# A change to a kernel

A Trainium2 kernel in raw Bass. Each change is traced through the code before it is run; then its result is given, and at the end why.

## The inputs

From the reference program:

~~~python
kernel_name = 'mk_recurrent_d1_jaxref_r8_4da4af'
~~~

The reference program's inputs, by name, type and shape:

~~~text
L0_attn_x: float32 [8, 512, 128]
L0_attn_Wkqv: float32 [4, 128, 384]
L0_attn_Wm1: float32 [4, 128, 256]
L0_attn_bm1: float32 [4, 256]
L0_attn_Wm2: float32 [4, 128, 128]
L0_attn_bm2: float32 [4, 128]
L0_attn_gn_g: float32 [4, 128]
L0_attn_gn_b: float32 [4, 128]
L0_attn_Wf1: float32 [4, 128, 256]
L0_attn_bf1: float32 [4, 256]
L0_attn_Wf2: float32 [4, 256, 128]
L0_attn_bf2: float32 [4, 128]
L0_attn_ln_g: float32 [4, 128]
L0_attn_ln_b: float32 [4, 128]
L0_ffn_gate_w: float32 [128, 8]
L0_ffn_w1: float32 [8, 128, 512]
L0_ffn_b1: float32 [8, 512]
L0_ffn_w2: float32 [8, 512, 128]
L0_ffn_b2: float32 [8, 128]
~~~

## The kernel

This version passes the check below. Parts that the changes do not touch are left out, as marked.

~~~python
import concourse.bass as bass
from concourse import mybir
from contextlib import ExitStack
def retention_moe_kernel(nc, x, Wkqv, Wm1, bm1, Wm2, bm2, gn_g, gn_b, Wf1, bf1, Wf2, bf2, ln_g, ln_b,
                         gate_w, w1, b1, w2, b2, row_floor, out):
    f32 = mybir.dt.float32
    i32 = mybir.dt.int32
    u32 = mybir.dt.uint32
    ALU = mybir.AluOpType
    ACT = mybir.ActivationFunctionType
    AX = mybir.AxisListType.X
    B, S, D = x.shape
    L = Wkqv.shape[0]
    E, FF = w1.shape[0], w1.shape[2]
    P = 128
    C = S // P
    KF = FF // P
    NT = B * C
    TOK = B * S
    SLOT_TILES = (TOK + E * (P - 1)) // P
    H1 = D + 1
    ROW = D + 2
    EPS = 1e-5
    TILE_LAG = 3
    TURN_TILES = SLOT_TILES // (L - 1)
    TILES = SLOT_TILES + TILE_LAG
    assert D == P and SLOT_TILES % (L - 1) == 0 and KF == C and TURN_TILES == 13
    x_slots = nc.dram_tensor("x_slots", [TILES * P, ROW], f32, kind="Internal").ap()
    y_rows = nc.dram_tensor("y_rows", [TOK + TILES * P, D], f32, kind="Internal").ap()
    ctx = ExitStack()
    with ctx:
        def sb(name, shape, dt=f32):
            return ctx.enter_context(nc.sbuf_tensor(name, shape, dt))
        def sem(name):
            return ctx.enter_context(nc.semaphore(name))
        pair = ctx.enter_context(nc.psum_tensor("pair", [P, 2, 512], f32))
        bank = {k: ctx.enter_context(nc.psum_tensor(f"bank{k}", [P, 512], f32)) for k in range(2, 8)}
        x_sb = sb("x_sb", [P, NT, D])
        xn = sb("xn", [P, NT, ROW])
        htok = sb("htok", [P, NT, H1])
        hT = sb("hT", [P, B, S])
# ... lines 42 to 46 left out
        all_w = sb("all_w", [P, L, 2 * D])
        all_w2 = sb("all_w2", [P, L, D])
        all_f1 = sb("all_f1", [P, L, 2 * D])
# ... lines 50 to 52 left out
        NPAR = 9
        GATE_B, VAL_B, W2_B, GN_G, GN_B, F_B, LN_G, LN_B = 0, 1, 2, 3, 4, 5, 7, 8
        all_par = sb("all_par", [P, L, NPAR])
# ... lines 56 to 63 left out
        ident = sb("ident", [P, P])
        causal = sb("causal", [P, P])
        before = sb("before", [P, P])
# ... lines 67 to 69 left out
        floor_sb = sb("floor_sb", [P, C])
        gate_sb = sb("gate_sb", [P, E])
# ... lines 72 to 103 left out
        NROWS = 10 * L
        R_BM1, R_BM2, R_GG, R_GB, R_BF1, R_BF2, R_LG, R_LB = (L * k for k in (0, 2, 3, 4, 5, 7, 8, 9))
        rows = sb("rows", [NROWS, P])
        rowsT = sb("rowsT", [P, NROWS])
        wkqv_sb = moe_b1[:, 0:3, :].rearrange("p e f -> p (e f)").rearrange("p (l f) -> p l f", l=L)
        wm1_sb = moe_b1[:, 3:5, :].rearrange("p e f -> p (e f)").rearrange("p (l f) -> p l f", l=L)
# ... lines 110 to 112 left out
        TE = NT * E
# ... lines 114 to 143 left out
        h_act = sb("h_act", [P, FF])
        h_T = sb("h_T", [P, FF])
        half_w = sb("half_w", [P, NT])
        y_tok = moe_w1
        sw = xn
        x_in = [sem(f"x_in{b}") for b in range(B)]
        kqv_in, m1_in, rows_in, small_in = sem("kqv_in"), sem("m1_in"), sem("rows_in"), sem("small_in")
        w2_in, f1_in, f2_in, ln_in = sem("w2_in"), sem("f1_in"), sem("f2_in"), sem("ln_in")
        experts_in, bias1_in = sem("experts_in"), sem("bias1_in")
        const_made = sem("const_made")
        fill_made, filled_out = sem("fill_made"), sem("filled_out")
        col_made, ids_made = sem("col_made"), sem("ids_made")
        ln_chain, ln_var, ln_rstd = sem("ln_chain"), sem("ln_var"), sem("ln_rstd")
        ln_shift = sem("ln_shift")
        xn_done, pe_xT, xT_done, pe_gate = sem("xn_done"), sem("pe_xT"), sem("xT_done"), sem("pe_gate")
        pe_wT, wT_done, pe_prod, prod_done = sem("pe_wT"), sem("wT_done"), sem("pe_prod"), sem("prod_done")
        pe_rows, rows_done, par_chain, par_done = sem("pe_rows"), sem("rows_done"), sem("par_chain"), sem("par_done")
        r_step, r_exp, pe_prefix, route_done = sem("r_step"), sem("r_exp"), sem("pe_prefix"), sem("route_done")
        r_shift = sem("r_shift")
        scattered = sem("scattered")
        m_set, w_set, w2_set = sem("m_set"), sem("w_set"), sem("w2_set")
        f1_set, f2_set, ln_set = sem("f1_set"), sem("f2_set"), sem("ln_set")
        pe_S, pe_q, pe_A, pe_u, pe_uT = sem("pe_S"), sem("pe_q"), sem("pe_A"), sem("pe_u"), sem("pe_uT")
# ... lines 167 to 185 left out
        def need(eng, s, v):
            if not isinstance(v, int) or v > 0:
                eng.wait_ge(s, v)
        def alone(eng, s, v):
            eng.wait_ge(s, v)
            if not isinstance(v, int):
                eng.sem_inc(passed, 1)
        def steps(eng, step, turns, width, lag):
            for t in range(width):
                step(0, t)
            with eng.Fori(1, turns) as l:
                for t in range(width):
                    step(l, t)
            for t in range(lag):
                step(turns, t)
        def at(l, t, late, width, count):
            b, l = (t - late) % width, l + (t - late) // width
            if isinstance(l, int) and (l < 0 or l * width + b >= count):
                return None
            return l * width + b, b, l
        LB = L * B
        LAG = 3
        EARLY, LATE, LATER, LAST = range(4)
        TURNS = [[LATE] if t in (0, 3, 5) else [EARLY, LATE] for t in range(B)]
        assert sum(map(len, TURNS)) == TURN_TILES
        def turn(l, t, place):
            if isinstance(l, int) and (l == 0 or l >= L):
                if l == 0 and t == B - 1 and place != EARLY:
                    j = place - LATE
                    return j, TURN_TILES - TILE_LAG + j
                return None
            if place not in TURNS[t]:
                return None
            k = sum(map(len, TURNS[:t])) + TURNS[t].index(place)
            return (l - 1) * TURN_TILES + TILE_LAG + k, k
        def turns_before(l, t, place):
            if isinstance(l, int) and l == 0:
                return max(0, place - LATE) if t == B - 1 else 0
            if isinstance(l, int) and l >= L:
                return TILES
            k = sum(map(len, TURNS[:t])) + sum(p < place for p in TURNS[t])
            return (l - 1) * TURN_TILES + TILE_LAG + k
        def expert(eng, loaded, j, k, behind):
            if behind == TILE_LAG and k >= 2:
                return loaded[k - 2]
            e = eng.value_load(tile_e[0:1, bass.ds(j - behind, 1)], min_val=0, max_val=E - 1)
            if behind == 1:
                loaded[k] = e
            return e
        def first_turns(j):
            return isinstance(j, int) and j < TILE_LAG
        def buffer_of(k):
            return k % 4 if k < 12 else 4
        def used_before(l, k):
            return (l - 1) * (3 if k < 12 else 1) + (k // 4 if k < 12 else 0)
        @block.sync
        def _(sp):
            def load_x(b):
                sp.dma_start(x_sb[:, b * C:(b + 1) * C, :],
                             x[b].rearrange("(c p) d -> p c d", p=P)).then_inc(x_in[b], 16)
            load_x(0)
            load_x(1)
            sp.dma_start(wkqv_sb, Wkqv.rearrange("l p f -> p l f")).then_inc(kqv_in, 16)
            load_x(2)
            sp.dma_start(wm1_sb, Wm1.rearrange("l p f -> p l f")).then_inc(m1_in, 16)
            load_x(3)
            sp.dma_start(all_f1[:, :, :], Wf1.rearrange("l p f -> p l f")).then_inc(f1_in, 16)
            sp.dma_start(gate_sb[:, :], gate_w).then_inc(small_in, 16)
            sp.dma_start(floor_sb[:, :], row_floor).then_inc(small_in, 16)
            for b in range(4, B):
                load_x(b)
            sp.dma_start(all_w2[:, :, :], Wm2.rearrange("l p d -> p l d")).then_inc(w2_in, 16)
            sp.dma_start(all_f2[:, :, :, :].rearrange("p l k d -> p (l k) d"),
                         Wf2.rearrange("l (k p) d -> p (l k) d", p=P)).then_inc(f2_in, 16)
            sp.dma_start(all_lg[:, :, :], ln_g.partition_broadcast(P)).then_inc(ln_in, 16)
            sp.dma_start(all_lb[:, :, :], ln_b.partition_broadcast(P)).then_inc(ln_in, 16)
            sp.wait_ge(fill_made, 2)
            slots = x_slots.rearrange("(t p) w -> p t w", p=P)
            sp.dma_start(slots[:, :, 0:H1],
                         fill.unsqueeze(1).broadcast_to([P, TILES, H1])).then_inc(filled_out, 16)
            with nc.allow_non_contiguous_dma(reason="one word a slot"):
                sp.dma_start(slots[:, :, H1:ROW].rearrange("p t w -> p (t w)"),
                             fill_id[:, :].bitcast(f32)).then_inc(filled_out, 16)
            sp.dma_start(moe_w1[:, :, :], w1.rearrange("e p f -> p e f")).then_inc(experts_in, 16)
            sp.dma_start(moe_w2[:, :, :, :].rearrange("p e k d -> p (e k) d"),
                         w2.rearrange("e (k p) d -> p (e k) d", p=P)).then_inc(experts_in, 16)
            sp.dma_start(moe_b2[:, :, :], b2.partition_broadcast(P)).then_inc(experts_in, 16)
            sp.wait_ge(prod_done, L)
            sp.wait_ge(filled_out, 32)
            sp.dma_start(moe_b1[:, :, :], b1.partition_broadcast(P)).then_inc(bias1_in, 16)
            sp.wait_ge(scattered, 16 * NT)
            def load_tile(j, k):
                if not isinstance(j, int):
                    alone(sp, pe_xt, j - TILE_LAG + 1)
                q = buffer_of(k)
                sp.dma_start(xt[q][:, :], x_slots[bass.ds(j * P, P), :]).then_inc(xt_in[q], 16)
            for j in range(TILE_LAG):
                load_tile(j, TURN_TILES - TILE_LAG + j)
            with nc.allow_non_contiguous_dma(reason="one word a slot"):
                sp.dma_start(slot_ids[:, :].bitcast(f32), slots[:, :, H1:ROW].rearrange("p t w -> p (t w)"))\
                    .then_inc(ids_in, 16)
            with sp.Fori(1, L) as l:
                for k in range(TURN_TILES):
                    load_tile((l - 1) * TURN_TILES + TILE_LAG + k, k)
            for q in range(5):
                sp.wait_ge(yt_out[q], 16 * (1 + used_before(L, q if q < 4 else 12)))
            sp.wait_ge(pe_h, TILES - 1)
            for b in range(B):
                sp.dma_start(y_tok[:, b, :].rearrange("p (c d) -> p c d", c=C),
                             y_rows[b * S:(b + 1) * S, :].rearrange("(c p) d -> p c d", p=P)).then_inc(y_in[b], 16)
            for b in range(B):
                sp.wait_ge(e_o, b + 1)
                sp.dma_start(out[b].rearrange("(c p) d -> p c d", p=P),
                             x_sb[:, b * C:(b + 1) * C, :]).then_inc(out_done, 16)
            sp.wait_ge(out_done, 16 * B)
        @block.gpsimd
        def _(pool):
# ... lines 303 to 313 left out
            pool.iota(fill_id[:, :], pattern=[[P, TILES]], base=TOK, channel_multiplier=1)\
                .then_inc(fill_made, 1)
            pool.memset(xn[:, :, D:H1], 1.0).then_inc(col_made, 1)
            pool.memset(htok[:, :, D:H1], 1.0).then_inc(col_made, 1)
            pool.iota(xn[:, :, H1:ROW].rearrange("p t w -> p (t w)").bitcast(i32), pattern=[[P, NT]],
                      base=0, channel_multiplier=1).then_inc(ids_made, 1)
            pool.iota(iota_e[:, :], pattern=[[1, E]], base=-E, channel_multiplier=0,
                      allow_small_or_imprecise_dtypes=True).then_inc(ids_made, 1)
            pool.iota(tile_at[:, :], pattern=[[1, TILES]], base=0, channel_multiplier=0,
                      allow_small_or_imprecise_dtypes=True).then_inc(ids_made, 1)
            pool.iota(filled[:, :], pattern=[[P, NT]], base=0, channel_multiplier=0,
                      allow_small_or_imprecise_dtypes=True).then_inc(ids_made, 1)
            def ln_pow(k, b):
                pool.wait_ge(ln_var, k + 1)
                pool.tensor_tensor(ln_rs[:, b % 2, :], ln_ve[:, b % 2, :], half_neg[:, :], ALU.pow)\
                    .then_inc(ln_rstd, 1)
# ... lines 330 to 332 left out
            def set_m(l):
                need(pool, pe_q, (l + 1) * B)
                pool.tensor_copy(m_l[:, :], next_m[:, l, :]).then_inc(m_set, 1)
            def set_w(l):
                need(pool, pe_a, l * B)
                need(pool, th_done, l * B)
                need(pool, gg_done, l * B)
                need(pool, act_done, l * B)
                pool.tensor_copy(par[:, GATE_B:VAL_B + 1], all_par[:, l, GATE_B:VAL_B + 1])
                pool.tensor_copy(w_l[:, :], all_w[:, l, :]).then_inc(w_set, 1)
            def set_w2(l):
                need(pool, pe_w2, l * B)
                need(pool, gn_affine, l * B)
                pool.tensor_copy(w2_l[:, :], all_w2[:, l, :])
                pool.tensor_copy(par[:, W2_B:GN_B + 1], all_par[:, l, W2_B:GN_B + 1]).then_inc(w2_set, 1)
            def set_f1(l):
                need(pool, G_done, l * B * 2)
                pool.tensor_copy(par[:, F_B:F_B + 2], all_par[:, l, F_B:F_B + 2])
                pool.tensor_copy(f1_l[:, :], all_f1[:, l, :]).then_inc(f1_set, 1)
            def set_f2(l):
                need(pool, pe_z, l * B)
                pool.tensor_copy(f2_l[:, :, :], all_f2[:, l, :, :]).then_inc(f2_set, 1)
            def set_ln(l):
                need(pool, hT_done, l * B)
                need(pool, htok_done, l * B)
                pool.tensor_copy(par[:, LN_G:LN_B + 1], all_par[:, l, LN_G:LN_B + 1])
                pool.tensor_copy(lg_l[:, :], all_lg[:, l, :])
                pool.tensor_copy(lb_l[:, :], all_lb[:, l, :]).then_inc(ln_set, 1)
            pool.wait_ge(prod_done, L)
            pool.wait_ge(par_done, 1)
            pool.wait_ge(w2_in, 16)
            pool.wait_ge(f1_in, 16)
            pool.wait_ge(f2_in, 16)
            pool.wait_ge(ln_in, 32)
            def scatter(first, last):
                for k in range(first, last):
                    pool.indirect_dma_start(x_slots[:, :], bass.IndirectOffsetOnAxis(ap=pos[:, k:k + 1], axis=0),
                                            xn[:, k, :], None).then_inc(scattered, 16)
            def step(l, t):
                first = isinstance(l, int) and l == 0
                ends = isinstance(l, int) and l == L
                if not ends and t in (1, 2):
                    (set_w2 if t == 1 else set_f2)(l)
                if w := at(l, t, 3, B, LB):
                    n, b, _ = w
                    if b == 0:
                        pool.wait_ge(ln_set, w[2] + 1)
                    pool.wait_ge(z_done, n + 1)
                    pool.tensor_tensor(hg[:, :, :], zhat[:, b % 2, :, :],
                                       lg_l[:, :].unsqueeze(1).broadcast_to([P, C, D]), ALU.mult)\
                        .then_inc(hg_done, 1)
                    pool.wait_ge(hg_done, n + 1)
                    pool.tensor_tensor(htok[:, b * C:(b + 1) * C, 0:D], hg[:, :, :],
                                       lb_l[:, :].unsqueeze(1).broadcast_to([P, C, D]), ALU.add)\
                        .then_inc(htok_done, 1)
                tile_rows(l, t, EARLY)
                if first and t >= 2:
                    if t == 2:
                        pool.wait_ge(route_done, 1)
                        pool.wait_ge(filled_out, 32)
                    scatter(NT * (t - 2) // (B - 2), NT * (t - 1) // (B - 2))
                if not ends and t in (0, 1, 2, B - 1):
                    {0: set_w, 1: set_f1, 2: set_ln, B - 1: set_m}[t](l)
                tile_rows(l, t, LATE)
                if w := at(l, t, 1, B, LB):
                    pool.wait_ge(gn_var, w[0] + 1)
                    pool.tensor_tensor(gn_rs[:, :], gn_ve[:, :], half_neg[:, 0:1], ALU.pow).then_inc(gn_rstd, 1)
                if w := at(l, t, 2, B, LB):
                    ln_pow(w[0] + B, w[1])
                if w := at(l, t, 1, B, LB):
                    n, b, _ = w
                    pool.wait_ge(gn_done, n + 1)
                    pool.tensor_tensor(y_sb[:, :], gn_sb[:, :], hT[:, b, :], ALU.add).then_inc(y_done, 1)
            def tile_rows(l, t, place):
                w = turn(l, t, place)
                if w is None or first_turns(w[0]):
                    return
                j, k = w
                q = buffer_of(k)
                pool.wait_ge(yt_out[q], 16 * (1 + used_before(l, k)))
                pool.tensor_copy(tile_ids[q][:, :], slot_ids[:, bass.ds(j - TILE_LAG, 1)]).then_inc(ids_set, 1)
                alone(pool, ids_set, j - TILE_LAG + 1)
                alone(pool, yt_done, j - TILE_LAG + 1)
                pool.indirect_dma_start(y_rows[:, :], bass.IndirectOffsetOnAxis(ap=tile_ids[q][:, :], axis=0),
                                        yt[q][:, :], None).then_inc(yt_out[q], 16)
# ... lines 418 to 439 left out
            for b in range(B):
                pool.wait_ge(e_s, b + 1)
                pool.tensor_tensor(x_sb[:, b * C:(b + 1) * C, :], x_sb[:, b * C:(b + 1) * C, :],
                                   u_sb[:, :, :] if b % 2 else A_sb[:, :, :], ALU.add).then_inc(e_o, 1)
        @block.scalar
        def _(act):
            for v, r in ((bm1.rearrange("l (k p) -> (l k) p", p=P), R_BM1), (bm2, R_BM2), (gn_g, R_GG),
                         (gn_b, R_GB), (bf1.rearrange("l (k p) -> (l k) p", p=P), R_BF1), (bf2, R_BF2),
                         (ln_g, R_LG), (ln_b, R_LB)):
                act.dma_start(rows[r:r + v.shape[0], :], v).then_inc(rows_in, 16)
            def ln_apply(k, b, dst, src, done):
                act.wait_ge(ln_shift, k + 1)
                for c in range(C):
                    last = act.activation(dst(c), src(c), ACT.Identity, bias=ln_nb[:, b % 2, c:c + 1],
                                          scale=ln_rs[:, b % 2, c:c + 1])
                last.then_inc(done, 1)
            for b in range(B + 1):
                if b < L:
                    act.wait_ge(pe_wT, b + 1)
                    need(act, pe_prod, b - 1)
                    act.activation(wT_sb[b % 2], bank[2 + b % 2][:, 0:3 * D], ACT.Copy).then_inc(wT_done, 1)
                if b < B:
                    ln_apply(b, b, lambda c: xn[:, b * C + c, 0:D], lambda c: x_sb[:, b * C + c, :], xn_done)
                if b:
                    act.wait_ge(pe_xT, b)
                    act.activation(hT[:, b - 1, :], pair[:, (b - 1) % 2, :], ACT.Copy).then_inc(xT_done, 1)
            def tile_in(l, t, place):
                w = turn(l, t, place)
                if w is not None and not (isinstance(w[0], int) and w[0] < 2):
                    act.wait_ge(pe_hT, w[0] - 1)
                    act.activation(h_T[:, :], bank[4][:, :], ACT.Copy).then_inc(hT_copied, 1)
            def tile_gelu(w):
                if w is not None and not (isinstance(w[0], int) and w[0] < 1):
                    act.wait_ge(hb_done, w[0])
                    act.activation(h_act[:, :], h_in[:, :], ACT.Gelu).then_inc(h_done, 1)
            def last_turn(l, t):
                if isinstance(l, int) and (l == 0 or t > 0):
                    return None
                return turn(l, t - 1, LATE) if t else ((l - 1) * TURN_TILES + TILE_LAG - 1, TURN_TILES - 1)
            def step(l, t):
                first = isinstance(l, int) and l == 0
                if w := at(l, t, 0, B, LB):
                    act.wait_ge(pe_q, w[0] + 1)
                    act.activation(q_sb[:, :], pair[:, 0, :], ACT.Copy).then_inc(q_done, 1)
                    if isinstance(l, int) and l == 0 and t == 0:
                        act.wait_ge(r_shift, 1)
                        act.activation(r_a[:, :, :], r_c[:, :, :], ACT.Exp).then_inc(r_exp, 1)
                tile_gelu(last_turn(l, t))
                if w := at(l, t, 3, B, LB):
                    n, b, _ = w
                    need(act, hg_done, n - 1)
                    ln_apply(n + B, b, lambda c: zhat[:, b % 2, c, :], lambda c: bank[7][:, c * D:(c + 1) * D], z_done)
                if w := at(l, t, 1, B, LB):
                    act.wait_ge(pe_g, w[0] + 1)
                    act.activation(th_sb[:, :], bank[3][:, :], ACT.Tanh, bias=par[:, GATE_B:GATE_B + 1],
                                   scale=0.5).then_inc(th_done, 1)
                    act.activation(gg_sb[:, :], bank[3][:, :], ACT.Identity, bias=par[:, GATE_B:GATE_B + 1],
                                   scale=0.5).then_inc(gg_done, 1)
                tile_in(l, t, EARLY)
                if w := at(l, t, 3, B, LB):
                    n, b, _ = w
                    act.wait_ge(pe_zT, n + 1)
                    if b == 0:
                        act.wait_ge(ln_set, w[2] + 1)
                    act.activation(hT[:, b, :], pair[:, 1, :], ACT.Identity, bias=par[:, LN_B:LN_B + 1],
                                   scale=par[:, LN_G:LN_G + 1]).then_inc(hT_done, 1)
                tile_gelu(turn(l, t, EARLY))
                if w := at(l, t, 2, B, LB):
                    for k in range(2):
                        act.wait_ge(pe_f1, w[0] * 2 + k + 1)
                        act.activation(G_sb[:, k, :], bank[3 + k][:, :], ACT.Gelu,
                                       bias=par[:, F_B + k:F_B + k + 1]).then_inc(G_done, 1)
                for place in (LATE, LATER, LAST):
                    tile_in(l, t, place)
                    if place == LATE and (w := at(l, t, 0, B, LB)):
                        act.wait_ge(pe_uT, w[0] + 1)
                        act.activation(uT_sb[:, :], bank[2][:, :], ACT.Copy).then_inc(uT_done, 1)
                    if place == LATE and (w := at(l, t, 1, B, LB)):
                        act.wait_ge(gn_affine, w[0] + 1)
                        act.activation(gn_sb[:, :], bank[6][:, :], ACT.Identity, bias=gn_bi[:, :],
                                       scale=gn_sc[:, :]).then_inc(gn_done, 1)
                    if first and place < LAST:
                        tile_gelu(turn(l, t, place))
# ... lines 523 to 534 left out
        def _(dve):
            loaded = {}
            def ln_stats(k, b, src):
                for c in range(C):
                    last = dve.bn_stats(ln_st[:, b % 2, c, :], src(c))
                last.then_inc(ln_chain, 1)
                alone(dve, ln_chain, 2 * k + 1)
                for c in range(C):
                    last = dve.bn_aggr(ln_mv[:, b % 2, c, :], ln_st[:, b % 2, c, :])
                last.then_inc(ln_chain, 1)
                dve.wait_ge(ln_chain, 2 * k + 2)
                dve.tensor_scalar(ln_ve[:, b % 2, :], ln_mv[:, b % 2, :, 1], EPS, None, ALU.add)\
                    .then_inc(ln_var, 1)
            def ln_shifts(k, b):
                dve.wait_ge(ln_rstd, k + 1)
                dve.scalar_tensor_tensor(ln_nb[:, b % 2, :], ln_mv[:, b % 2, :, 0], -1.0, ln_rs[:, b % 2, :],
                                         ALU.mult, ALU.mult).then_inc(ln_shift, 1)
            bm1T = rowsT[:, R_BM1:R_BM1 + 2 * L].rearrange("p (l k) -> p l k", k=2)
            bf1T = rowsT[:, R_BF1:R_BF1 + 2 * L].rearrange("p (l k) -> p l k", k=2)
            def products(l):
                dve.wait_ge(pe_prod, l + 1)
                src = bank[4 + l % 2]
                dve.tensor_copy(next_m[:, (l - 1) % L, :], src[:, 0:D])
                dve.tensor_copy(all_w[:, l, :], src[:, D:3 * D])
                dve.tensor_tensor(all_par[:, l, F_B:F_B + 2], bf1T[:, l, :], src[:, 3 * D:3 * D + 2],
                                  ALU.subtract).then_inc(prod_done, 1)
            for b in range(B + 1):
                if b < B:
                    dve.wait_ge(x_in[b], 16)
                    need(dve, xn_done, b - 1)
                    ln_stats(b, b, lambda c: x_sb[:, b * C + c, :])
                if b:
                    ln_shifts(b - 1, b - 1)
                if b == 1:
                    dve.wait_ge(pe_rows, 1)
                    dve.tensor_copy(rowsT[:, :], bank[6][:, 0:NROWS]).then_inc(rows_done, 1)
                    dve.wait_ge(rows_done, 1)
                    dve.tensor_scalar(all_par[:, :, GATE_B], bm1T[:, :, 1], 0.5, None, ALU.mult)
                    dve.tensor_copy(all_par[:, :, VAL_B], bm1T[:, :, 0])
                    dve.tensor_copy(all_par[:, :, W2_B], rowsT[:, R_BM2:R_BM2 + L])
                    dve.tensor_copy(all_par[:, :, GN_G], rowsT[:, R_GG:R_GG + L])
                    dve.tensor_tensor(all_par[:, :, GN_B], rowsT[:, R_GB:R_GB + L], rowsT[:, R_BF2:R_BF2 + L],
                                      ALU.add)
                    dve.tensor_copy(all_par[:, :, LN_G], rowsT[:, R_LG:R_LG + L])
                    dve.tensor_copy(all_par[:, :, LN_B], rowsT[:, R_LB:R_LB + L]).then_inc(par_done, 1)
                if 4 <= b < 4 + L:
                    products(b - 4)
            done = [0]
            def chain(inst):
                inst.then_inc(r_step, 1)
                done[0] += 1
                dve.wait_ge(r_step, done[0])
            def over_e(v):
                return v.unsqueeze(2).broadcast_to([P, NT, E])
            def over_t(v):
                return v.unsqueeze(1).broadcast_to([P, NT, E])
            def choose():
                dve.wait_ge(ids_made, 4)
                dve.wait_ge(pe_gate, B)
                chain(dve.tensor_copy(r_lg[:, :, :].rearrange("p t e -> p (t e)"), bank[7][:, 0:TE]))
                chain(dve.tensor_reduce(r_mx[:, :], r_lg[:, :, :], AX, ALU.max))
                dve.tensor_tensor(r_c[:, :, :], r_lg[:, :, :], over_e(r_mx[:, :]), ALU.subtract).then_inc(r_shift, 1)
                chain(dve.tensor_tensor(r_oh[:, :, :], r_lg[:, :, :], over_e(r_mx[:, :]), ALU.is_equal))
                chain(dve.tensor_tensor(r_lg[:, :, :], r_oh[:, :, :], over_t(iota_e[:, :]), ALU.mult))
# ... lines 599 to 632 left out
            def step(l, t):
                if w := at(l, t, 0, B, LB):
                    n, b, _ = w
                    dve.wait_ge(pe_S, n + 1)
                    dve.tensor_copy(S_sb[:, 0, :], pair[:, 1, 0:H1]).then_inc(S_part, 1)
                    for c in range(1, C - 1):
                        dve.wait_ge(S_part, n * (C - 2) + c)
# ... lines 640 to 657 left out
                    dve.scalar_tensor_tensor(act_sb[:, :], bank[2][:, :], par[:, VAL_B:VAL_B + 1], gate_t[:, :],
                                             ALU.add, ALU.mult).then_inc(act_done, 1)
                tile_hidden(l, t, EARLY)
                if w := at(l, t, 0, B, LB):
                    n, b, _ = w
                    dve.wait_ge(pe_u, n + 1)
                    row_sum = u_pair[:, :, :, D]
                    two = lambda v: v[:, :].rearrange("p (k c) -> p k c", k=2)
                    dve.tensor_tensor(two(rs1), row_sum, two(floor_sb), ALU.max).then_inc(u_chain, 1)
                    dve.wait_ge(u_chain, n * 3 + 1)
                    dve.scalar_tensor_tensor(two(rs2), row_sum, -1.0, two(rs1), ALU.mult, ALU.max)\
                        .then_inc(u_chain, 1)
                    dve.wait_ge(u_chain, n * 3 + 2)
# ... lines 671 to 688 left out
                for place_ in (LATE, LATER, LAST):
                    tile_out(l, t, place_)
                    tile_expert(l, t, place_)
                    if place_ == LATE and (w := at(l, t, 1, B, LB)):
# ... lines 693 to 696 left out
                        dve.scalar_tensor_tensor(gn_nv[:, :], gn_m[:, 0:1], gn_m[:, 0:1], gn_m[:, 1:2],
                                                 ALU.mult, ALU.subtract).then_inc(gn_chain, 1)
                        dve.wait_ge(gn_chain, n * 4 + 2)
                        dve.tensor_scalar(gn_ve[:, :], gn_nv[:, :], -1.0, EPS, ALU.mult, ALU.add).then_inc(gn_var, 1)
# ... lines 701 to 717 left out
            def tile_out(l, t, place_):
                w = turn(l, t, place_)
                if w is None or first_turns(w[0]):
                    return
                j, k = w
                q = buffer_of(k)
                e = expert(dve, loaded, j, k, TILE_LAG)
                bias = moe_b2[:, bass.ds(e, 1), :].rearrange("p a f -> p (a f)")
                dve.wait_ge(yt_out[q], 16 * (1 + used_before(l, k)))
                dve.wait_ge(pe_y, j - TILE_LAG + 1)
                dve.tensor_tensor(yt[q][:, :], bank[5][:, 0:D], bias, ALU.add).then_inc(yt_done, 1)
            def tile_expert(l, t, place_):
                w = turn(l, t, place_)
                if w is not None and not (isinstance(w[0], int) and w[0] < 1):
                    expert(dve, loaded, w[0], w[1], 1)
# ... lines 733 to 756 left out
                                  sw[:, b * C:(b + 1) * C, 0:D], ALU.mult).then_inc(e_s, 1)
        @block.tensor
        def _(pe):
            mm = nc.tensor.matmul
            loaded = {}
            pe.wait_ge(const_made, 6)
            pe.wait_ge(rows_in, 16 * 8)
            pe.transpose(bank[6][:, 0:NROWS], rows[:, :], ident[0:NROWS, 0:NROWS]).then_inc(pe_rows, 1)
            def weights_T(l):
                need(pe, wT_done, l - 1)
                for j, part in enumerate((1, 0, 2)):
                    last = pe.transpose(bank[2 + l % 2][:, j * D:(j + 1) * D],
                                        wkqv_sb[:, l, part * D:(part + 1) * D], ident[:, :])
                last.then_inc(pe_wT, 1)
            def products(l):
                pe.wait_ge(wT_done, l + 1)
                need(pe, prod_done, l - 1)
                dst, src = bank[4 + l % 2], wT_sb[l % 2]
                mm(dst[:, 0:D], src[:, 0:D], src[:, D:2 * D], start=True, stop=True)
                mm(dst[:, D:3 * D], src[:, 2 * D:3 * D], wm1_sb[:, l, :], start=True, stop=True)
                for k in range(2):
                    last = mm(dst[:, 3 * D + k:3 * D + k + 1], all_f1[:, l, k * D:(k + 1) * D],
                              rowsT[:, R_BF2 + l:R_BF2 + l + 1], start=True, stop=True)
                last.then_inc(pe_prod, 1)
            for b in range(B + 1):
                if b == 0:
                    pe.wait_ge(kqv_in, 16)
                if b < L:
                    weights_T(b)
                if b < B:
                    pe.wait_ge(xn_done, b + 1)
                    need(pe, xT_done, b - 1)
                    for c in range(C):
                        last = pe.transpose(pair[:, b % 2, c * P:(c + 1) * P], xn[:, b * C + c, 0:D], ident[:, :])
                    last.then_inc(pe_xT, 1)
                if 1 <= b <= L:
                    if b == 1:
                        pe.wait_ge(m1_in, 16)
                        pe.wait_ge(f1_in, 16)
                        pe.wait_ge(rows_done, 1)
                    products(b - 1)
                if b:
                    if b == 1:
                        pe.wait_ge(small_in, 32)
                    pe.wait_ge(xT_done, b)
                    for c in range(C):
                        k = (b - 1) * C + c
                        last = mm(bank[7][:, k * E:(k + 1) * E], hT[:, b - 1, c * P:(c + 1) * P], gate_sb[:, :],
                                  start=True, stop=True)
                    last.then_inc(pe_gate, 1)
            pe.wait_ge(col_made, 2)
            pe.wait_ge(prod_done, L)
            def tile_back(l, t, place, gelu_read):
                w = turn(l, t, place)
                if w is None:
                    return
                j, k = w
                if not first_turns(j):
                    e = expert(pe, loaded, j, k, TILE_LAG)
                    of_e = [moe_w2[:, bass.ds(e, 1), i, :].rearrange("p a d -> p (a d)") for i in range(KF)]
                    pe.wait_ge(hT_copied, j - 2)
                    pe.wait_ge(hb_done, j - 1)
                    for i in range(KF):
                        last = mm(bank[5][:, 0:D], h_T[:, i * P:(i + 1) * P], of_e[i],
                                  start=i == 0, stop=i == KF - 1)
                    last.then_inc(pe_y, 1)
                if not (isinstance(j, int) and j < 2):
                    pe.wait_ge(h_done, j - 1)
                    pe.wait_ge(xtT_done, j)
                    pe.wait_ge(G_done, gelu_read)
                    for i in range(KF):
                        last = pe.transpose(bank[4][:, i * P:(i + 1) * P], h_act[:, i * P:(i + 1) * P], ident[:, :])
                    last.then_inc(pe_hT, 1)
            def tile_front(l, t, place, gelu_read):
                w = turn(l, t, place)
                if w is None:
                    return
                j, k = w
                if not (isinstance(j, int) and j < 1):
                    e = expert(pe, loaded, j, k, 1)
                    of_e = moe_w1[:, bass.ds(e, 1), :].rearrange("p a f -> p (a f)")
                    if isinstance(j, int) and j == 1:
                        pe.wait_ge(experts_in, 48)
                    pe.wait_ge(xtT_done, j)
                    if isinstance(j, int):
                        need(pe, hb_done, j - 1)
                    need(pe, yt_done, j - 2)
                    mm(bank[5][:, :], xtT[:, :], of_e,
                       start=True, stop=True).then_inc(pe_h, 1)
                q = buffer_of(k)
                before_l = used_before(l, k) + (1 if q >= 2 else 0) if not isinstance(l, int) else 0
                pe.wait_ge(xt_in[q], 16 * (before_l + 1))
                need(pe, hT_copied, j - 1)
                pe.wait_ge(G_done, gelu_read)
                pe.transpose(bank[4][:, 0:P], xt[q][:, 0:D], ident[:, :]).then_inc(pe_xt, 1)
            def step(l, t):
                first = isinstance(l, int) and l == 0
                if w := at(l, t, 0, B, LB):
                    n, b, _ = w
                    tok = (lambda c: xn[:, b * C + c, 0:H1]) if first else (lambda c: htok[:, b * C + c, :])
                    if not first:
                        pe.wait_ge(htok_done, n - B + 1)
                        pe.wait_ge(hT_done, n - B + 1)
                    need(pe, u_done, n)
                    for c in range(C - 1):
                        last = mm(pair[:, 1, c * H1:(c + 1) * H1], tok(c)[:, 0:D], tok(c), start=True, stop=True)
                    last.then_inc(pe_S, 1)
                    if b == 0:
                        pe.wait_ge(m_set, w[2] + 1)
                    mm(pair[:, 0, :], m_l[:, :], hT[:, b, :], start=True, stop=True).then_inc(pe_q, 1)
                if w := at(l, t, 1, B, LB):
                    n, b, _ = w
                    pe.wait_ge(uT_done, n + 1)
                    if b == 0:
                        pe.wait_ge(w_set, w[2] + 1)
                    need(pe, gn_chain, 4 * n - 3)
                    mm(bank[3][:, :], w_l[:, D:2 * D], uT_sb[:, :], start=True, stop=True).then_inc(pe_g, 1)
                    mm(bank[2][:, :], w_l[:, 0:D], uT_sb[:, :], start=True, stop=True).then_inc(pe_a, 1)
                n2 = l * B + t - 2
                tile_back(l, t, EARLY, n2 * 2)
                if w := at(l, t, 0, B, LB):
                    n, b, _ = w
                    pe.wait_ge(q_done, n + 1)
                    for c in range(C):
                        at_c = slice(c * P, (c + 1) * P)
                        last = mm(pair[:, 0, at_c], hT[:, b, at_c], q_sb[:, at_c], start=True, stop=True)
                    last.then_inc(pe_A, 1)
                tile_front(l, t, EARLY, n2 * 2)
                if w := at(l, t, 3, B, LB):
                    n, b, _ = w
                    pe.wait_ge(z_done, n + 1)
                    need(pe, S_done, n + LAG + 1 if not (isinstance(n, int) and n + LAG >= LB) else LB)
                    need(pe, u_done, n + LAG if not (isinstance(n, int) and n + LAG >= LB) else LB)
                    for c in range(C):
# ... lines 891 to 910 left out
                    for c in range(C):
                        dst = pair[:, c // 2, (c % 2) * H1:(c % 2 + 1) * H1]
                        last = mm(dst, A_sb[:, c, :], tok(c), start=True, stop=c == 0)
                        if c:
                            last = mm(dst, q_sb[:, c * P:(c + 1) * P], S_sb[:, c - 1, :], start=False, stop=True)
                    last.then_inc(pe_u, 1)
                if w := at(l, t, 1, B, LB):
                    n, b, _ = w
                    pe.wait_ge(act_done, n + 1)
                    if b == 0:
                        pe.wait_ge(w2_set, w[2] + 1)
                    need(pe, gn_done, n)
                    mm(bank[6][:, :], w2_l[:, :], act_sb[:, :], start=True, stop=True).then_inc(pe_w2, 1)
                tile_back(l, t, LATE, n2 * 2 + 2)
                if w := at(l, t, 2, B, LB):
# ... lines 926 to 936 left out
                if w := at(l, t, 1, B, LB):
# ... lines 938 to 940 left out
                    pe.wait_ge(gg_done, n + 1)
                    mm(bank[3][:, 0:2], mean_of[:, :], gs[:, :], start=True, stop=True).then_inc(pe_gn, 1)
                tile_front(l, t, LATE, n2 * 2 + 2)
                if w := at(l, t, 0, B, LB):
# ... lines 945 to 953 left out
                if isinstance(l, int) and l == 0 and t == 0:
                    pe.wait_ge(r_shift, 2)
                    oh = r_oh[:, :, :].rearrange("p t e -> p (t e)")
                    mm(bank[5][:, 0:TE], before[:, :], oh, start=True, stop=True)
                    mm(bank[5][:, TE:2 * TE], ones[:, 0:P], oh, start=True, stop=True).then_inc(pe_prefix, 1)
                if isinstance(l, int) and l == 0 and t == B - 2:
                    pe.wait_ge(route_done, 1)
            steps(pe, step, L, B, LAG)
_INS = ['L0_attn_x', 'L0_attn_Wkqv', 'L0_attn_Wm1', 'L0_attn_bm1', 'L0_attn_Wm2', 'L0_attn_bm2', 'L0_attn_gn_g',
        'L0_attn_gn_b', 'L0_attn_Wf1', 'L0_attn_bf1', 'L0_attn_Wf2', 'L0_attn_bf2', 'L0_attn_ln_g', 'L0_attn_ln_b',
        'L0_ffn_gate_w', 'L0_ffn_w1', 'L0_ffn_b1', 'L0_ffn_w2', 'L0_ffn_b2']
def kernel(**inputs):
# ... lines 966 to 971 left out
    for name in _INS:
        a = np.ascontiguousarray(inputs[name])
        arrays[f"in_{name}"] = a
        args.append(nc.dram_tensor(f"in_{name}", a.shape, mb.dt.from_np(a.dtype), kind="ExternalInput").ap())
    B, S, D = inputs['L0_attn_x'].shape
    i = np.arange(S, dtype=np.float32).reshape(S // 128, 128).T
    arrays["row_floor"] = np.ascontiguousarray(np.sqrt(np.float32(D)) * (1 + np.sqrt(i))).astype(np.float32)
    args.append(nc.dram_tensor("row_floor", arrays["row_floor"].shape, mb.dt.float32, kind="ExternalInput").ap())
    out = nc.dram_tensor("out", (B, S, D), mb.dt.float32, kind="ExternalOutput").ap()
# ... lines 981 to 984 left out
~~~

## The check

Each version is built for the chip and then run in the instruction-level simulator with its race detector on. The run must end, and the outputs must be finite and agree with the reference within bounds. A version can fail by a data race, a semaphore race, a deadlock, NaN or inf, wrong values, a read of memory that it has not written, or a refusal by the build. The simulator fills memory that was never written with NaN and refuses most reads of bytes that still belong to an earlier tile.

## Change 1, to the kernel above

~~~diff
--- before.py
+++ after.py
@@ -24,7 +24,7 @@
     TILE_LAG = 3
     TURN_TILES = SLOT_TILES // (L - 1)
     TILES = SLOT_TILES + TILE_LAG
-    assert D == P and SLOT_TILES % (L - 1) == 0 and KF == C and TURN_TILES == 13
+    assert D == P and SLOT_TILES % (L - 1) == 0 and KF == C and B == 2 * L and TURN_TILES == 13
     x_slots = nc.dram_tensor("x_slots", [TILES * P, ROW], f32, kind="Internal").ap()
     y_rows = nc.dram_tensor("y_rows", [TOK + TILES * P, D], f32, kind="Internal").ap()
     ctx = ExitStack()
@@ -157,7 +157,7 @@
         ln_shift = sem("ln_shift")
         xn_done, pe_xT, xT_done, pe_gate = sem("xn_done"), sem("pe_xT"), sem("xT_done"), sem("pe_gate")
         pe_wT, wT_done, pe_prod, prod_done = sem("pe_wT"), sem("wT_done"), sem("pe_prod"), sem("prod_done")
-        pe_rows, rows_done, par_chain, par_done = sem("pe_rows"), sem("rows_done"), sem("par_chain"), sem("par_done")
+        pe_rows, rows_done, pe_fb, par_done = sem("pe_rows"), sem("rows_done"), sem("pe_fb"), sem("par_done")
         r_step, r_exp, pe_prefix, route_done = sem("r_step"), sem("r_exp"), sem("pe_prefix"), sem("route_done")
         r_shift = sem("r_shift")
         scattered = sem("scattered")
@@ -245,15 +245,18 @@
                              x[b].rearrange("(c p) d -> p c d", p=P)).then_inc(x_in[b], 16)
             load_x(0)
             load_x(1)
-            sp.dma_start(wkqv_sb, Wkqv.rearrange("l p f -> p l f")).then_inc(kqv_in, 16)
-            load_x(2)
             sp.dma_start(wm1_sb, Wm1.rearrange("l p f -> p l f")).then_inc(m1_in, 16)
-            load_x(3)
+            for b in range(2, 6):
+                load_x(b)
+            sp.dma_start(gate_sb[:, :], gate_w).then_inc(small_in, 16)
+            load_x(6)
+            load_x(7)
+            for v, r in ((bm1.rearrange("l (k p) -> (l k) p", p=P), R_BM1), (bm2, R_BM2), (gn_g, R_GG),
+                         (gn_b, R_GB), (bf1.rearrange("l (k p) -> (l k) p", p=P), R_BF1), (bf2, R_BF2),
+                         (ln_g, R_LG), (ln_b, R_LB)):
+                sp.dma_start(rows[r:r + v.shape[0], :], v).then_inc(rows_in, 16)
             sp.dma_start(all_f1[:, :, :], Wf1.rearrange("l p f -> p l f")).then_inc(f1_in, 16)
-            sp.dma_start(gate_sb[:, :], gate_w).then_inc(small_in, 16)
             sp.dma_start(floor_sb[:, :], row_floor).then_inc(small_in, 16)
-            for b in range(4, B):
-                load_x(b)
             sp.dma_start(all_w2[:, :, :], Wm2.rearrange("l p d -> p l d")).then_inc(w2_in, 16)
             sp.dma_start(all_f2[:, :, :, :].rearrange("p l k d -> p (l k) d"),
                          Wf2.rearrange("l (k p) d -> p (l k) d", p=P)).then_inc(f2_in, 16)
@@ -443,10 +446,7 @@
                                    u_sb[:, :, :] if b % 2 else A_sb[:, :, :], ALU.add).then_inc(e_o, 1)
         @block.scalar
         def _(act):
-            for v, r in ((bm1.rearrange("l (k p) -> (l k) p", p=P), R_BM1), (bm2, R_BM2), (gn_g, R_GG),
-                         (gn_b, R_GB), (bf1.rearrange("l (k p) -> (l k) p", p=P), R_BF1), (bf2, R_BF2),
-                         (ln_g, R_LG), (ln_b, R_LB)):
-                act.dma_start(rows[r:r + v.shape[0], :], v).then_inc(rows_in, 16)
+            act.dma_start(wkqv_sb, Wkqv.rearrange("l p f -> p l f")).then_inc(kqv_in, 16)
             def ln_apply(k, b, dst, src, done):
                 act.wait_ge(ln_shift, k + 1)
                 for c in range(C):
@@ -454,12 +454,12 @@
                                           scale=ln_rs[:, b % 2, c:c + 1])
                 last.then_inc(done, 1)
             for b in range(B + 1):
+                if b < B:
+                    ln_apply(b, b, lambda c: xn[:, b * C + c, 0:D], lambda c: x_sb[:, b * C + c, :], xn_done)
                 if b < L:
                     act.wait_ge(pe_wT, b + 1)
                     need(act, pe_prod, b - 1)
                     act.activation(wT_sb[b % 2], bank[2 + b % 2][:, 0:3 * D], ACT.Copy).then_inc(wT_done, 1)
-                if b < B:
-                    ln_apply(b, b, lambda c: xn[:, b * C + c, 0:D], lambda c: x_sb[:, b * C + c, :], xn_done)
                 if b:
                     act.wait_ge(pe_xT, b)
                     act.activation(hT[:, b - 1, :], pair[:, (b - 1) % 2, :], ACT.Copy).then_inc(xT_done, 1)
@@ -555,9 +555,7 @@
                 dve.wait_ge(pe_prod, l + 1)
                 src = bank[4 + l % 2]
                 dve.tensor_copy(next_m[:, (l - 1) % L, :], src[:, 0:D])
-                dve.tensor_copy(all_w[:, l, :], src[:, D:3 * D])
-                dve.tensor_tensor(all_par[:, l, F_B:F_B + 2], bf1T[:, l, :], src[:, 3 * D:3 * D + 2],
-                                  ALU.subtract).then_inc(prod_done, 1)
+                dve.tensor_copy(all_w[:, l, :], src[:, D:3 * D]).then_inc(prod_done, 1)
             for b in range(B + 1):
                 if b < B:
                     dve.wait_ge(x_in[b], 16)
@@ -565,7 +563,9 @@
                     ln_stats(b, b, lambda c: x_sb[:, b * C + c, :])
                 if b:
                     ln_shifts(b - 1, b - 1)
-                if b == 1:
+                if 2 <= b < 2 + L:
+                    products(b - 2)
+                if b == B - 1:
                     dve.wait_ge(pe_rows, 1)
                     dve.tensor_copy(rowsT[:, :], bank[6][:, 0:NROWS]).then_inc(rows_done, 1)
                     dve.wait_ge(rows_done, 1)
@@ -576,9 +576,10 @@
                     dve.tensor_tensor(all_par[:, :, GN_B], rowsT[:, R_GB:R_GB + L], rowsT[:, R_BF2:R_BF2 + L],
                                       ALU.add)
                     dve.tensor_copy(all_par[:, :, LN_G], rowsT[:, R_LG:R_LG + L])
-                    dve.tensor_copy(all_par[:, :, LN_B], rowsT[:, R_LB:R_LB + L]).then_inc(par_done, 1)
-                if 4 <= b < 4 + L:
-                    products(b - 4)
+                    dve.tensor_copy(all_par[:, :, LN_B], rowsT[:, R_LB:R_LB + L])
+            dve.wait_ge(pe_fb, 1)
+            dve.tensor_tensor(all_par[:, :, F_B:F_B + 2], bf1T, bank[6][:, NROWS:NROWS + 2 * L]
+                              .rearrange("p (l k) -> p l k", k=2), ALU.subtract).then_inc(par_done, 1)
             done = [0]
             def chain(inst):
                 inst.then_inc(r_step, 1)
@@ -760,8 +761,6 @@
             mm = nc.tensor.matmul
             loaded = {}
             pe.wait_ge(const_made, 6)
-            pe.wait_ge(rows_in, 16 * 8)
-            pe.transpose(bank[6][:, 0:NROWS], rows[:, :], ident[0:NROWS, 0:NROWS]).then_inc(pe_rows, 1)
             def weights_T(l):
                 need(pe, wT_done, l - 1)
                 for j, part in enumerate((1, 0, 2)):
@@ -773,37 +772,43 @@
                 need(pe, prod_done, l - 1)
                 dst, src = bank[4 + l % 2], wT_sb[l % 2]
                 mm(dst[:, 0:D], src[:, 0:D], src[:, D:2 * D], start=True, stop=True)
-                mm(dst[:, D:3 * D], src[:, 2 * D:3 * D], wm1_sb[:, l, :], start=True, stop=True)
-                for k in range(2):
-                    last = mm(dst[:, 3 * D + k:3 * D + k + 1], all_f1[:, l, k * D:(k + 1) * D],
-                              rowsT[:, R_BF2 + l:R_BF2 + l + 1], start=True, stop=True)
-                last.then_inc(pe_prod, 1)
-            for b in range(B + 1):
+                mm(dst[:, D:3 * D], src[:, 2 * D:3 * D], wm1_sb[:, l, :], start=True, stop=True).then_inc(pe_prod, 1)
+            def logits(b):
+                pe.wait_ge(xT_done, b + 1)
+                for c in range(C):
+                    k = b * C + c
+                    last = mm(bank[7][:, k * E:(k + 1) * E], hT[:, b, c * P:(c + 1) * P], gate_sb[:, :],
+                              start=True, stop=True)
+                last.then_inc(pe_gate, 1)
+            for b in range(B):
+                pe.wait_ge(xn_done, b + 1)
+                need(pe, xT_done, b - 1)
+                for c in range(C):
+                    last = pe.transpose(pair[:, b % 2, c * P:(c + 1) * P], xn[:, b * C + c, 0:D], ident[:, :])
+                last.then_inc(pe_xT, 1)
                 if b == 0:
                     pe.wait_ge(kqv_in, 16)
                 if b < L:
                     weights_T(b)
-                if b < B:
-                    pe.wait_ge(xn_done, b + 1)
-                    need(pe, xT_done, b - 1)
-                    for c in range(C):
-                        last = pe.transpose(pair[:, b % 2, c * P:(c + 1) * P], xn[:, b * C + c, 0:D], ident[:, :])
-                    last.then_inc(pe_xT, 1)
                 if 1 <= b <= L:
                     if b == 1:
                         pe.wait_ge(m1_in, 16)
-                        pe.wait_ge(f1_in, 16)
-                        pe.wait_ge(rows_done, 1)
                     products(b - 1)
-                if b:
-                    if b == 1:
-                        pe.wait_ge(small_in, 32)
-                    pe.wait_ge(xT_done, b)
-                    for c in range(C):
-                        k = (b - 1) * C + c
-                        last = mm(bank[7][:, k * E:(k + 1) * E], hT[:, b - 1, c * P:(c + 1) * P], gate_sb[:, :],
-                                  start=True, stop=True)
-                    last.then_inc(pe_gate, 1)
+                if b >= L:
+                    if b == L:
+                        pe.wait_ge(small_in, 16)
+                    logits(b - L)
+                if b == B - 2:
+                    pe.wait_ge(rows_in, 16 * 8)
+                    pe.transpose(bank[6][:, 0:NROWS], rows[:, :], ident[0:NROWS, 0:NROWS]).then_inc(pe_rows, 1)
+            pe.wait_ge(rows_done, 1)
+            pe.wait_ge(f1_in, 16)
+            for l in range(L):
+                for k in range(2):
+                    i = NROWS + 2 * l + k
+                    last = mm(bank[6][:, i:i + 1], all_f1[:, l, k * D:(k + 1) * D],
+                              rowsT[:, R_BF2 + l:R_BF2 + l + 1], start=True, stop=True)
+            last.then_inc(pe_fb, 1)
             pe.wait_ge(col_made, 2)
             pe.wait_ge(prod_done, L)
             def tile_back(l, t, place, gelu_read):
@@ -851,6 +856,7 @@
                 pe.transpose(bank[4][:, 0:P], xt[q][:, 0:D], ident[:, :]).then_inc(pe_xt, 1)
             def step(l, t):
                 first = isinstance(l, int) and l == 0
+                start = first and t == 0
                 if w := at(l, t, 0, B, LB):
                     n, b, _ = w
                     tok = (lambda c: xn[:, b * C + c, 0:H1]) if first else (lambda c: htok[:, b * C + c, :])
@@ -864,6 +870,8 @@
                     if b == 0:
                         pe.wait_ge(m_set, w[2] + 1)
                     mm(pair[:, 0, :], m_l[:, :], hT[:, b, :], start=True, stop=True).then_inc(pe_q, 1)
+                    if start:
+                        logits(L)
                 if w := at(l, t, 1, B, LB):
                     n, b, _ = w
                     pe.wait_ge(uT_done, n + 1)
@@ -881,6 +889,8 @@
                         at_c = slice(c * P, (c + 1) * P)
                         last = mm(pair[:, 0, at_c], hT[:, b, at_c], q_sb[:, at_c], start=True, stop=True)
                     last.then_inc(pe_A, 1)
+                    if start:
+                        logits(L + 1)
                 tile_front(l, t, EARLY, n2 * 2)
                 if w := at(l, t, 3, B, LB):
                     n, b, _ = w
@@ -914,6 +924,9 @@
                         if c:
                             last = mm(dst, q_sb[:, c * P:(c + 1) * P], S_sb[:, c - 1, :], start=False, stop=True)
                     last.then_inc(pe_u, 1)
+                    if start:
+                        logits(L + 2)
+                        logits(L + 3)
                 if w := at(l, t, 1, B, LB):
                     n, b, _ = w
                     pe.wait_ge(act_done, n + 1)
~~~

### Trace

1. Hunks in order.
 - Assert adds `B == 2 * L`.
 - `par_chain` is renamed to `pe_fb`.
 - SP: `wkqv_sb` load leaves; the eight `rows` loads come over from ACT; `gate_sb`, `all_f1` and `floor_sb` are reordered.
 - ACT: issues `wkqv_sb`; `ln_apply` moves ahead of the `wT_sb` copy.
 - DVE `products`: the `F_B` subtraction leaves, `prod_done` moves to the `all_w` copy.
 - DVE loop: `products(b - 2)`; the rows block moves to `b == B - 1`; one `F_B` subtraction from `bank[6]` after `pe_fb`, carrying `par_done`.
 - PE prologue: the rows transpose moves to `b == B - 2`, `logits` becomes a function, the loop shrinks to `range(B)`, the bias products go to `bank[6]`, and the wait on `small_in` becomes 16.
 - PE `step`: `logits(L)` to `logits(L + 3)` inside step (0, 0), writing `bank[7]`.

2. Sizes. `TURNS` sums to 13 with three single entries, so B is 8 and L is 4. `SLOT_TILES` is 39, and the gelu and transpose widths give FF = 512 and C = 4. Then S = 512, NT = 32, E = 8, TE = 256, NROWS = 40. The assert holds. The name `par_chain` appears in no other printed line.

3. Does moving `wkqv_sb` to ACT break its sharing with `moe_b1`? SP overwrites `moe_b1` after `prod_done` reaches L. The fourth `prod_done` follows `pe_prod` 4, which follows every transpose of `wkqv_sb` and read of `wm1_sb`. PE still waits `kqv_in` 16 and `m1_in` 16, each fed by one DMA. This closes on `sp.wait_ge(prod_done, L)`.

4. Prologue cycle between ACT, PE and DVE. ACT b=0 now does `ln_apply(0)` first and then waits `pe_wT` 1; PE b=0 transposes x after `xn_done` 1, then does `weights_T(0)`. At b=1 PE waits `xn_done` 2, and ACT reaches it after `wT_done` 1, then the copy of hT[0]. DVE `products(0)` at b=2 waits `pe_prod` 1, made at PE b=1 after `wT_done` 1. At b=6 PE transposes the rows after `xn_done` 7, which needs `ln_shift` 7, made by DVE at b=7 before its `pe_rows` wait. PE b=7 needs `ln_shift` 8, made at DVE b=8, after `rows_done`. No cycle is found there.

5. `bank[6]`. The transpose fills columns 0 to 39; DVE reads them before `rows_done`; PE waits it and writes 40 to 47 by four layers of two columns. DVE reads 40 to 47 after `pe_fb` 1. The tensor is 512 columns wide and all groups are single matmuls. Pool waits `par_done` 1 before it sets parameters, and the later `pe_w2` write sits behind `w_set`. The DVE subtraction has only one PSUM tensor input, `bf1T` being in SBUF. Closed.

6. `small_in`. Two loads raise it by 16 each: `gate_sb[:, :], gate_w` and `floor_sb[:, :], row_floor`. Both are issued by SP with no wait between them or before them. The old prologue waited 32, the sum of both. The new line is `pe.wait_ge(small_in, 16)` at b = 4.
 Can 16 be met while `gate_sb` is still partly missing? The DMA page of the Trainium skill says each DMA's count arrives from engines that finish independently. It says two DMAs in flight sharing a semaphore can meet the first threshold early with the second's increments, and asks for one semaphore per in-flight slot. It also says that DMAs on one queue are not ordered in completion.
 Gate might contribute 12 and floor 4, and the wait passes. Nothing on SP waits for gate before floor is issued: between them stand two x loads, eight row loads and the `all_f1` load, all without waits. The floor increment is not ordered with PE's wait either, for no SP line waits on PE first. So different increments can meet this wait. This stays open as a fault.

7. The same change drops the only printed wait that counted the `floor_sb` load. DVE reads it in `dve.tensor_tensor(two(rs1), row_sum, two(floor_sb), ALU.max)` behind `pe_u`, whose PE predecessors formerly included `small_in` 32. A DVE wait may stand in omitted lines, so this is only possible.

8. `pair` at the prologue's end. The old loop ran to b = 8 and waited `xT_done` 8. The new loop ends at b = 7: it writes `pair[:, 1]` after `xT_done` 6, and `logits(3)` waits `xT_done` 4. Then follow `rows_done`, `f1_in`, `col_made` and `prod_done` 4.
 Does any of these imply ACT's copy of hT[7] from `pair[:, 1]`? `rows_done` comes before `ln_shift` 8, so before `xn_done` 8 and the copy; `prod_done` 4 is made at DVE b = 5. Neither implies it.
 Step (0, 0) then writes `pair[:, 1, c * H1:(c + 1) * H1]` with no wait beyond `need(pe, u_done, 0)`, which emits nothing. PE can therefore overwrite, or collide with, the bank that ACT still reads. `pe_q` on `pair[:, 0]` waits `m_set`, which does not imply `xT_done` 7 either. This is a second fault, a data race, later than step 6.

9. Moved logits. The loop gives `logits(0)` to `logits(3)` at b = 4 to 7, and the step gives 4 to 7, so `pe_gate` reaches 8, what `choose` waits for. Each logits call waits its own `xT_done`, and `bank[7]` is not read before `pe_gate` 8. A `choose` call before the S and A work of DVE would hang, since `logits(6)` and `logits(7)` stand after `pe_u`; the call's place is left out, so nothing rests on it.

10. Weighing. Two faults stand on printed lines. The `small_in` wait at PE b = 4 comes first: two unordered DMAs feed one semaphore, and a threshold of 16 cannot tell them apart. The write of `pair[:, 1]` without `xT_done` 8 comes after the prologue. A checker that took one queue's DMAs as ordered would go on to the second and report a data race. The forecast is a semaphore race on `small_in`, with the `pair` race as the close alternative.

Verdict before the run: it fails with a semaphore race (chance of passing: 5 in 100).

### Result

The version failed with a semaphore race.

~~~text
SemaphoreRace: PE (I-3669) waits for semaphore $111 small_in >= 16, which can be met by SP (I-59) (incremented it to 16) and also by SP (I-71) (incremented it to 32): on hardware the wait may pass after either.
~~~

## Trying a fix

Step 6 found this: `small_in` ($111) reaches 16 through SP's I-59, the gate load, or I-71, the floor load, since either may finish first. PE's I-3669 must count 32, which also restores step 7's cover. Step 8's `pair` race needs `xT_done` B.

~~~diff
--- before.py
+++ after.py
@@ -250,4 +250,5 @@
                 load_x(b)
             sp.dma_start(gate_sb[:, :], gate_w).then_inc(small_in, 16)
+            sp.dma_start(floor_sb[:, :], row_floor).then_inc(small_in, 16)
             load_x(6)
             load_x(7)
@@ -257,5 +258,4 @@
                 sp.dma_start(rows[r:r + v.shape[0], :], v).then_inc(rows_in, 16)
             sp.dma_start(all_f1[:, :, :], Wf1.rearrange("l p f -> p l f")).then_inc(f1_in, 16)
-            sp.dma_start(floor_sb[:, :], row_floor).then_inc(small_in, 16)
             sp.dma_start(all_w2[:, :, :], Wm2.rearrange("l p d -> p l d")).then_inc(w2_in, 16)
             sp.dma_start(all_f2[:, :, :, :].rearrange("p l k d -> p (l k) d"),
@@ -797,5 +797,5 @@
                 if b >= L:
                     if b == L:
-                        pe.wait_ge(small_in, 16)
+                        pe.wait_ge(small_in, 32)
                     logits(b - L)
                 if b == B - 2:
@@ -810,4 +810,5 @@
                               rowsT[:, R_BF2 + l:R_BF2 + l + 1], start=True, stop=True)
             last.then_inc(pe_fb, 1)
+            pe.wait_ge(xT_done, B)
             pe.wait_ge(col_made, 2)
             pe.wait_ge(prod_done, L)
~~~

A count of 32 needs both loads complete, so neither can stand in for the other, and `pe_u` again follows the floor load. The eighth `xT_done` puts ACT's last reads of `pair` before step (0, 0). It cannot cycle: ACT needs only `pe_xT` 8 and `ln_shift` 8, both reachable before that wait. The remaining risk is the place of `choose`, left out: before the A work on DVE it would deadlock against `logits(L + 3)`. Chance of passing: 82 in 100.

The patched version passed the check.

The pass confirms that the wait of 32 clears the message and that no hang follows; the patched version was not run on a chip. The patch cures the fault, but `logits(0)` now waits for the floor load too, and that load's later place is given up. "PE's I-3669 must count 32" is too strong: with a semaphore for each load, 16 would do. The `xT_done` wait, never tested alone, closes step 8's race by the printed lines.

## Why change 1 failed

An increment that a wait did not count is safe if it is ordered after the wait, or after the increments that the wait counted. Floor's was ordered after neither, since SP issues that load with no wait before it, and DMAs on one queue need not complete in order, as the DMA page of the Trainium skill says. Before the change PE waited for 32, the sum of both loads. On hardware PE could read partly stale `gate_sb` and route wrongly; this was not run.

The trace in hindsight. The forecast was right, and step 6 decided it. Step 8's second fault, the write of `pair[:, 1]` without `xT_done` 8, holds on the printed lines, but no message reported it; the patched version closes it with `pe.wait_ge(xT_done, B)`. Step 7's doubt about `floor_sb` rested on left-out DVE lines; the wait of 32 on PE covers that read again through `pe_u`, and the runs do not settle whether a DVE wait stood there. Step 9 leaves the place of `choose` open; the patched version leaves the moved logits as they are, so its pass shows no hang there.

To carry over. Where a wait on a semaphore shared by several DMAs asks for less than their full sum, check that each increment it does not count is ordered after the wait or after the increments it counts; otherwise another load in flight can supply those counts. Check too which readers relied on the dropped remainder.
